# Two-branch cross-attention with output projection, bias and residual, in split float32r

A Trainium2 kernel in raw Bass, and a series of changes to it. Each change is traced through the code, then its result is given.

The kernel walks 16 tiles of 256 queries, each in 5 groups of 4 heads, and calls one tile and group a unit; a register loop runs pairs of tiles between an unrolled first and last pair. The tensor engine projects queries, computes rough scores for the maxima, scores, row sums and weighted values, and applies the output projection, with the operands of the query and output projections and of the scores split into high and low float32r parts. The scalar engine takes exponentials and high parts, the vector engine maxima, low parts and normalisation, the Pool engine subtractions and additions in SBUF, and the sync queue all DMAs. Buffers such as `q_stack`, `max_rows` and `scaled` have two slots chosen by unit parity, and the PSUM banks `a_ps` and `b_ps` alternate. Counting semaphores, with values computed from the unit number, order every transfer between engines.

## The inputs

The reference program's inputs, by name, type and shape:

~~~text
x: float32 [2, 2048, 640]
ctx_2048: float32 [2, 154, 1024]
L0_xattn_Wq: float32 [640, 640]
L0_xattn_Wk: float32 [640, 1024]
L0_xattn_Wv: float32 [640, 1024]
L0_xattn_Wk_ip: float32 [640, 1024]
L0_xattn_Wv_ip: float32 [640, 1024]
L0_xattn_Wo: float32 [640, 640]
L0_xattn_bo: float32 [640]
~~~

## The kernel

This version passes the check below.

~~~python
from contextlib import ExitStack
import numpy as np
import concourse.bass as bass
from concourse import mybir
ACT = mybir.ActivationFunctionType
ALU = mybir.AluOpType
AXIS = mybir.AxisListType
F32 = mybir.dt.float32
F32R = mybir.dt.float32r
P = 128
BATCHES, SEQ, C, CTX_C = 2, 2048, 640, 1024
HEADS, KEYS, BRANCHES = 20, 77, 2
D = C // HEADS
SCALE = float(np.float32(1.0) / np.sqrt(np.float32(D)))
GROUP = P // D
GROUPS = C // P
CTX_CHUNKS = CTX_C // P
N = 256
SUB = N // P
TILES = BATCHES * SEQ // N
STEPS = TILES // BATCHES
UNITS = TILES * GROUPS
BLK = GROUP * KEYS
SHIFT_ROW = 3 * D
STACK = SHIFT_ROW + BRANCHES
MAXES = SUB * BRANCHES
A_ITEMS = MAXES + 1
SPREAD_LAG = 5
OUT_LAG = 10
HALF = D // 2
WARM_UP = 7
PIECES = [(0, 1), (1, 2), (2, 4), (4, 6), (6, 8)]
DMA = 16
class Unit:
    def __init__(self, t, c):
        carry, c = divmod(c, GROUPS * BATCHES)
        self.t, self.c = t + carry, c
        self.batch, self.g = divmod(c, GROUPS)
        self.slot = c % 2
        self.fixed = isinstance(self.t, int)
    def plus(self, k):
        return Unit(self.t, self.c + k)
    def tile_plus(self, k):
        return Unit(self.t, self.c - self.g + k * GROUPS)
    def number(self, scale=1, plus=0):
        return self.t * (GROUPS * BATCHES * scale) + (self.c * scale + plus)
    def tile(self, scale=1, plus=0):
        return self.t * (BATCHES * scale) + (self.batch * scale + plus)
    def uses_of_slot(self, scale=1):
        return self.t * (GROUPS * BATCHES // 2 * scale) + (self.c // 2 + 1) * scale
    def exists(self):
        return not self.fixed or 0 <= self.t < STEPS
def wait(eng, sem, value):
    if not isinstance(value, int) or value > 0:
        eng.wait_ge(sem, value)
def build(nc, x_d, ctx_d, wq_d, wk_d, wv_d, wo_d, bo_d, out_d):
    with ExitStack() as stack:
        def sbuf(name, shape, dt=F32, scope=stack):
            return scope.enter_context(nc.sbuf_tensor(name, shape, dt))
        def psum(name):
            return stack.enter_context(nc.psum_tensor(name, [P, 512], F32))
        def sem(name):
            return stack.enter_context(nc.semaphore(name))
        wq_hi = sbuf("wq_hi", [P, GROUPS, C], F32R)
        wo_hi = sbuf("wo_hi", [P, GROUPS, C], F32R)
        with ExitStack() as raw:
            wq_raw = sbuf("wq_raw", [P, GROUPS, C], scope=raw)
            wo_raw = sbuf("wo_raw", [P, GROUPS, C], scope=raw)
        wq_lo = sbuf("wq_lo", [P, GROUPS, C], F32R)
        wo_lo = sbuf("wo_lo", [P, GROUPS, C], F32R)
        k_stack = sbuf("k_stack", [P, BRANCHES, HEADS, BATCHES, KEYS], F32R)
        k_diag = sbuf("k_diag", [P, BRANCHES, GROUPS, BATCHES, GROUP, KEYS], F32R)
        v = sbuf("v", [P, BRANCHES, BATCHES, C])
        bo = sbuf("bo", [P, GROUPS])
        ident = sbuf("ident", [P, P])
        sum_first = sbuf("sum_first", [P, D])
        sum_one = sbuf("sum_one", [P, 2 * D])
        low_rows = sbuf("low_rows", [P, 1])
        spread = sbuf("spread", [P, BRANCHES * GROUPS, GROUP, D], F32R)
        x_raw = sbuf("x_raw", [P, GROUPS, N])
        x_hi = sbuf("x_hi", [P, BATCHES, GROUPS, N], F32R)
        x_lo = sbuf("x_lo", [P, BATCHES, GROUPS, N], F32R)
        q_hi = sbuf("q_hi", [P, 2, N], F32R)
        q_stack = sbuf("q_stack", [P, 2, GROUP, N], F32R)
        row_max = sbuf("row_max", [P, 2, BRANCHES, GROUP, SUB])
        max_rows = sbuf("max_rows", [BRANCHES * SUB * GROUP, 2, P], F32R)
        with ExitStack() as before:
            stage = [sbuf(f"stage{i}", [P, CTX_CHUNKS * C], scope=before) for i in range(BRANCHES)]
            ctx = sbuf("ctx", [P, BRANCHES, CTX_CHUNKS, BATCHES, KEYS], scope=before)
        probs = sbuf("probs", [P, GROUP, BRANCHES * N])
        scaled = sbuf("scaled", [P, 2, BRANCHES * N])
        attn_hi = sbuf("attn_hi", [P, BATCHES, GROUPS, N], F32R)
        pv_sb = sbuf("pv_sb", [P, GROUPS, BRANCHES * N])
        attn_lo = sbuf("attn_lo", [P, BATCHES, GROUPS, N], F32R)
        res = sbuf("res", [P, GROUPS, N])
        inv = sbuf("inv", [P, N])
        inv_hi = sbuf("inv_hi", [P, N], F32R)
        inv_parts = sbuf("inv_parts", [P, N], F32R)
        y = sbuf("y", [P, 2, N])
        v_chan = [stage[0][:, (GROUP + 2) * BRANCHES * N + br * GROUPS * BATCHES * KEYS:][:, 0:GROUPS * BATCHES * KEYS]
                  .rearrange("p (g n) -> p g n", g=GROUPS) for br in range(BRANCHES)]
        q_ps = psum("q_ps")
        x_ps = psum("x_ps")
        a_ps = [psum("a_ps0"), psum("a_ps1")]
        b_ps = [psum("b_ps0"), psum("b_ps1")]
        pv_ps = psum("pv_ps")
        sum_ps = psum("sum_ps")
        x_loaded = sem("x_loaded")
        wq_loaded, wo_loaded = sem("wq_loaded"), sem("wo_loaded")
        bo_loaded = sem("bo_loaded")
        ctx_loaded = [[sem(f"ctx_loaded{br}_{n}") for n in range(len(PIECES))] for br in range(BRANCHES)]
        wk_loaded = [[sem(f"wk_loaded{br}_{n}") for n in range(len(PIECES))] for br in range(BRANCHES)]
        wv_loaded = [[sem(f"wv_loaded{br}_{n}") for n in range(len(PIECES))] for br in range(BRANCHES)]
        wq_hi_done, wq_lo_done = sem("wq_hi_done"), sem("wq_lo_done")
        wo_hi_done, wo_lo_done = sem("wo_hi_done"), sem("wo_lo_done")
        zeroed = sem("zeroed")
        consts = sem("consts")
        low_rows_done = sem("low_rows_done")
        shift_done = sem("shift_done")
        rows_picked = sem("rows_picked")
        k_acc = sem("k_acc")
        k_hi_done = sem("k_hi_done")
        k_lo_done = sem("k_lo_done")
        k_copied = [sem(f"k_copied{n}") for n in range(2)]
        v_acc = sem("v_acc")
        v_kept = [sem(f"v_kept{n}") for n in range(2)]
        v_turned = sem("v_turned")
        v_done = [sem(f"v_done{n}") for n in range(2)]
        v_zeroed = sem("v_zeroed")
        probs_zeroed = sem("probs_zeroed")
        x_hi_done, x_lo_done = sem("x_hi_done"), sem("x_lo_done")
        q_acc = sem("q_acc")
        q_hi_done = sem("q_hi_done")
        q_top_done = sem("q_top_done")
        q_low_done = sem("q_low_done")
        q_third = [sem(f"q_third{s}") for s in range(2)]
        a_ready, a_drained = sem("a_ready"), sem("a_drained")
        max_in = [sem(f"max_in{s}") for s in range(2)]
        b_ready, b_drained = sem("b_ready"), sem("b_drained")
        pv_ready = sem("pv_ready")
        pv_drained = sem("pv_drained")
        inv_done = sem("inv_done")
        sums_kept = sem("sums_kept")
        inv_spread = sem("inv_spread")
        out_ready = sem("out_ready")
        scaled_done = sem("scaled_done")
        y_done = sem("y_done")
        y_added = sem("y_added")
        last_added = sem("last_added")
        attn_done = sem("attn_done")
        attn_hi_done, attn_lo_done = sem("attn_hi_done"), sem("attn_lo_done")
        res_loaded = [sem(f"res_loaded{m}") for m in range(GROUPS)]
        stored = sem("stored")
        INV_STEPS = 3
        K_ITEMS = BRANCHES * GROUPS
        k_banks = [a_ps, b_ps]
        v_banks = [[pv_ps, sum_ps], b_ps]
        turn_banks = [x_ps, pv_ps, sum_ps]
        def group_cols(g):
            return slice(g // 2 * BATCHES * KEYS, (g // 2 + 1) * BATCHES * KEYS)
        LAST = Unit(STEPS - 1, GROUPS)
        last_out = [x_ps, pv_ps, x_ps, pv_ps, x_ps, *a_ps, *b_ps, q_ps]
        LAST_CHUNKS = [LAST.plus(m) for m in range(-GROUPS, GROUPS)]
        def last_place(c):
            return x_raw[:, c.g, :] if c.number() >= LAST.number() else res[:, c.g, :]
        block = stack.enter_context(nc.Block())
        def stages(emit):
            def pair(t):
                for c in range(GROUPS * BATCHES):
                    emit(Unit(t, c))
            pair(0)
            with emit.engine.Fori(1, STEPS - 1) as t:
                pair(t)
            pair(STEPS - 1)
        @block.sync
        def _(sp):
            def pieces(weights, br, loaded, with_ctx=False):
                w = stage[br][:].rearrange("p (k c) -> p k c", k=CTX_CHUNKS)
                for n, (first, end) in enumerate(PIECES):
                    if with_ctx:
                        sp.dma_start(ctx[:, br, first:end], ctx_d[:, br, first:end]).then_inc(ctx_loaded[br][n], DMA)
                    sp.dma_start(w[:, first:end], weights[br, :, first:end]).then_inc(loaded[br][n], DMA)
            pieces(wk_d, 0, wk_loaded, with_ctx=True)
            pieces(wk_d, 1, wk_loaded, with_ctx=True)
            sp.dma_start(wq_raw[:], wq_d).then_inc(wq_loaded, DMA)
            sp.dma_start(x_raw[:], x_d[0, 0]).then_inc(x_loaded, DMA)
            sp.dma_start(bo[:], bo_d).then_inc(bo_loaded, DMA)
            sp.wait_ge(k_acc, 1)
            pieces(wv_d, 0, wv_loaded)
            sp.wait_ge(k_acc, 2)
            pieces(wv_d, 1, wv_loaded)
            sp.dma_start(wo_raw[:], wo_d).then_inc(wo_loaded, DMA)
            sp.wait_ge(x_lo_done, 1)
            sp.dma_start(x_raw[:], x_d[0, 1]).then_inc(x_loaded, DMA)
            def maxima(u):
                wait(sp, a_drained, u.number(A_ITEMS, A_ITEMS))
                for br in range(BRANCHES):
                    sp.dma_start(q_stack[SHIFT_ROW + br:SHIFT_ROW + br + 1, u.slot].bitcast(F32),
                                 max_rows[br * SUB * GROUP:(br + 1) * SUB * GROUP, u.slot, :].bitcast(F32)
                                 ).then_inc(max_in[u.slot], DMA)
            def store(c):
                wait(sp, y_added, c.number(1, 1))
                sp.dma_start(out_d[c.t, c.batch, :, c.g, :], res[:, c.g, :]).then_inc(stored, DMA)
            def load_residual(c):
                wait(sp, stored, c.number(DMA, (1 - GROUPS) * DMA))
                if c.fixed and c.number() == 0:
                    sp.wait_ge(v_acc, BRANCHES)
                sp.dma_start(res[:, c.g, :], x_d[c.t, c.batch, :, c.g, :]).then_inc(res_loaded[c.g], DMA)
            def third_block(u):
                wait(sp, q_top_done, u.number(1, 1))
                sp.dma_start(q_stack[2 * D:3 * D, u.slot].bitcast(F32),
                             q_stack[0:D, u.slot].bitcast(F32)).then_inc(q_third[u.slot], DMA)
            def emit(u):
                ahead = u.tile_plus(2)
                if u.plus(1).exists():
                    maxima(u.plus(1))
                if u.plus(2).exists():
                    third_block(u.plus(2))
                if u.plus(-OUT_LAG).exists():
                    store(u.plus(-OUT_LAG))
                if u.plus(GROUPS - OUT_LAG).exists():
                    load_residual(u.plus(GROUPS - OUT_LAG))
                if u.g == 2 and ahead.exists():
                    wait(sp, x_lo_done, u.tile(1, 2))
                    sp.dma_start(x_raw[:], x_d[ahead.t, ahead.batch]).then_inc(x_loaded, DMA)
            third_block(Unit(0, 0))
            maxima(Unit(0, 0))
            third_block(Unit(0, 1))
            emit.engine = sp
            stages(emit)
            for n, c in enumerate(LAST_CHUNKS):
                sp.wait_ge(last_added, n + 1)
                sp.dma_start(out_d[c.t, c.batch, :, c.g, :], last_place(c)).then_inc(stored, DMA)
            sp.wait_ge(stored, TILES * GROUPS * DMA)
        @block.gpsimd
        def _(pool):
            nc.gpsimd.memset(ident[:], 0.0).then_inc(consts, 1)
            pool.wait_ge(consts, 1)
            nc.gpsimd.affine_select(out=ident[:], in_=ident[:], compare_op=ALU.not_equal, fill=1.0, base=0,
                                    pattern=[[-1, P]], channel_multiplier=1).then_inc(consts, 1)
            nc.gpsimd.memset(sum_one[:], 0.0).then_inc(consts, 1)
            nc.gpsimd.memset(sum_first[:], 1.0).then_inc(consts, 1)
            pool.wait_ge(consts, 4)
            nc.gpsimd.memset(sum_one[:, D - 1:2 * D:HALF], 1.0).then_inc(consts, 1)
            for c in (0, HALF):
                nc.gpsimd.memset(sum_first[:, c + 1:c + BRANCHES * GROUPS], 0.0).then_inc(consts, 1)
            nc.gpsimd.memset(k_diag[:, 1].bitcast(F32), 0.0).then_inc(zeroed, 1)
            nc.gpsimd.memset(spread[:].bitcast(F32), 0.0).then_inc(consts, 1)
            for step, row in enumerate((0, HALF)):
                pool.wait_ge(consts, 8 + step)
                nc.gpsimd.affine_select(out=spread[:], in_=spread[:], compare_op=ALU.not_equal, fill=1.0, base=-row,
                                        pattern=[[-1, BRANCHES * GROUPS], [-D, GROUP], [0, D]],
                                        channel_multiplier=1).then_inc(consts, 1)
            def split_x(u):
                wait(pool, x_hi_done, u.tile(1, 1))
                nc.gpsimd.tensor_tensor(x_lo[:, u.batch], x_raw[:], x_hi[:, u.batch].bitcast(F32),
                                        ALU.subtract).then_inc(x_lo_done, 1)
            def add_branches(u):
                wait(pool, scaled_done, u.number(1, 1))
                s = u.slot
                nc.gpsimd.tensor_tensor(scaled[:, s, 0:N], scaled[:, s, 0:N], scaled[:, s, N:2 * N],
                                        ALU.add).then_inc(attn_done, 1)
            def attn_low(u):
                wait(pool, attn_hi_done, u.number(1, 1))
                nc.gpsimd.tensor_tensor(attn_lo[:, u.batch, u.g, :], scaled[:, u.slot, 0:N], attn_hi[:, u.batch, u.g, :].bitcast(F32),
                                        ALU.subtract).then_inc(attn_lo_done, 1)
            def add_residual(c):
                wait(pool, y_done, c.number(1, 1))
                wait(pool, res_loaded[c.g], c.tile(DMA, DMA))
                nc.gpsimd.tensor_tensor(res[:, c.g, :], y[:, c.slot, :], res[:, c.g, :], ALU.add).then_inc(y_added, 1)
            def emit(u):
                ahead, norm, chunk = u.tile_plus(1), u.plus(-1 - SPREAD_LAG), u.plus(-OUT_LAG)
                if norm.exists():
                    add_branches(norm)
                    attn_low(norm)
                if u.g == 1 and ahead.exists() and not (u.fixed and u.number() == 1):
                    split_x(ahead)
                if chunk.exists():
                    add_residual(chunk)
            split_x(Unit(0, 0))
            split_x(Unit(0, GROUPS))
            emit.engine = pool
            stages(emit)
            add_branches(LAST.plus(-1))
            attn_low(LAST.plus(-1))
            add_branches(LAST)
            for g in range(GROUPS):
                if g + 1 < GROUPS:
                    add_branches(LAST.plus(g + 1))
                attn_low(LAST.plus(g))
        @block.scalar
        def _(act):
            def q_high(u):
                wait(act, q_acc, u.number(1, 1))
                wait(act, a_ready, u.number(A_ITEMS, -A_ITEMS))
                wait(act, q_low_done, u.number(1, -1))
                nc.scalar.activation(q_hi[:, u.slot, :], q_ps[:, 0:N], ACT.Copy).then_inc(q_hi_done, 1)
            def q_top(u, heads):
                wait(act, b_ready, u.number(GROUP, -GROUP))
                wait(act, q_hi_done, u.number(1, 1))
                for j in heads:
                    done = nc.scalar.activation(q_stack[0:D, u.slot, j, :],
                                                q_hi[j * D:(j + 1) * D, u.slot, :].bitcast(F32), ACT.Copy)
                    if j == GROUP - 1:
                        done.then_inc(q_top_done, 1)
            def exp(u, j):
                wait(act, b_ready, u.number(GROUP, j + 1))
                if j == 0:
                    wait(act, pv_ready, u.number())
                nc.scalar.activation(probs[0:KEYS, j, :], b_ps[j % 2][0:KEYS, :], ACT.Exp).then_inc(b_drained, 1)
            def keep_pv(u):
                wait(act, pv_ready, u.number(1, 1))
                wait(act, scaled_done, u.number(1, 1 - SPREAD_LAG))
                nc.scalar.activation(pv_sb[:, u.g, :], pv_ps[:], ACT.Copy).then_inc(pv_drained, 1)
            def split_x(u):
                wait(act, x_loaded, u.tile(DMA, DMA))
                wait(act, q_acc, u.number(1, -GROUPS))
                nc.scalar.activation(x_hi[:, u.batch], x_raw[:], ACT.Copy).then_inc(x_hi_done, 1)
            def keep_sums(u):
                wait(act, pv_ready, u.number(1, GROUPS))
                wait(act, inv_done, u.tile(INV_STEPS))
                nc.scalar.activation(inv[:], sum_ps[:, 0:N], ACT.Copy).then_inc(sums_kept, 1)
            def add_bias(c):
                wait(act, out_ready, c.number(1, 1))
                nc.scalar.activation(y[:, c.slot, :], x_ps[:, 0:N], ACT.Identity, bias=bo[:, c.g:c.g + 1]).then_inc(y_done, 1)
            def attn_high(u):
                wait(act, attn_done, u.number(1, 1))
                nc.scalar.activation(attn_hi[:, u.batch, u.g, :], scaled[:, u.slot, 0:N], ACT.Copy).then_inc(attn_hi_done, 1)
            def emit(u):
                before, ahead, nxt = u.tile_plus(-1), u.tile_plus(2), u.plus(2)
                norm, chunk = u.plus(-1 - SPREAD_LAG), u.plus(-OUT_LAG)
                exp(u, 0)
                exp(u, 1)
                if u.plus(-1).exists():
                    keep_pv(u.plus(-1))
                if u.g == 0 and before.exists():
                    keep_sums(before)
                exp(u, 2)
                if norm.exists():
                    attn_high(norm)
                exp(u, 3)
                if nxt.exists():
                    q_high(nxt)
                    q_top(nxt, range(GROUP))
                if chunk.exists():
                    add_bias(chunk)
                if u.g == GROUPS - 1 and ahead.exists():
                    split_x(ahead)
                if u.fixed and u.number() == 0:
                    split_x(Unit(0, GROUPS))
                if u.fixed and u.number() in range(GROUPS):
                    weight_high(wo_hi[:, u.g], wo_raw[:, u.g], wo_loaded, wo_hi_done)
            def weight_high(hi, raw, loaded, done):
                act.wait_ge(loaded, DMA)
                nc.scalar.activation(hi, raw, ACT.Copy).then_inc(done, 1)
            def keys_high(item):
                br, g = divmod(item, GROUPS)
                act.wait_ge(k_acc, br + 1)
                if g >= 2:
                    act.wait_ge(k_lo_done, item - 1)
                for j in range(GROUP):
                    rows = slice(j * D, (j + 1) * D)
                    done = nc.scalar.activation(
                        k_diag[rows, br, g, :, j, :],
                        k_banks[br][g % 2][rows, group_cols(g)].rearrange("p (b n) -> p b n", b=BATCHES),
                        ACT.Copy, scale=SCALE)
                done.then_inc(k_hi_done, 1)
                act.wait_ge(k_hi_done, item + 1)
                for j in range(GROUP):
                    nc.scalar.activation(k_stack[0:D, br, g * GROUP + j],
                                         k_diag[j * D:(j + 1) * D, br, g, :, j, :].bitcast(F32),
                                         ACT.Copy).then_inc(k_copied[0], 1)
            def keep_v(br):
                act.wait_ge(v_acc, br + 1)
                nc.scalar.activation(v_chan[br][:, 0::2],
                                     v_banks[br][0][:, 0:3 * BATCHES * KEYS].rearrange("p (g n) -> p g n", g=3),
                                     ACT.Copy).then_inc(v_kept[0], 1)
            def place_v(item):
                br, g = divmod(item, GROUPS)
                act.wait_ge(v_turned, item + 1)
                nc.scalar.activation(v[0:KEYS, br, :, g * P:(g + 1) * P],
                                     turn_banks[item % 3][0:KEYS, 0:BATCHES * P].rearrange("p (b c) -> p b c", b=BATCHES),
                                     ACT.Copy).then_inc(v_done[0], 1)
            act.wait_ge(consts, 2)
            act.wait_ge(shift_done, 1)
            for br in range(BRANCHES):
                nc.scalar.activation(k_stack[SHIFT_ROW:STACK, br], k_stack[SHIFT_ROW:STACK, br].bitcast(F32), ACT.Copy,
                                     scale=ident[SHIFT_ROW:STACK, SHIFT_ROW + br:SHIFT_ROW + br + 1]).then_inc(rows_picked, 1)
            act.wait_ge(zeroed, 2)
            for item in range(GROUPS):
                keys_high(item)
            weight_high(wq_hi[:], wq_raw[:], wq_loaded, wq_hi_done)
            split_x(Unit(0, 0))
            for item in range(GROUPS, K_ITEMS):
                keys_high(item)
            keep_v(0)
            q_high(Unit(0, 0))
            q_top(Unit(0, 0), range(GROUP))
            act.wait_ge(v_zeroed, 1)
            for item in range(0, GROUPS, 2):
                place_v(item)
            keep_v(1)
            q_high(Unit(0, 1))
            for item in range(GROUPS + 1, K_ITEMS, 2):
                place_v(item)
            q_top(Unit(0, 1), range(GROUP))
            act.wait_ge(probs_zeroed, 1)
            act.wait_ge(bo_loaded, DMA)
            emit.engine = act
            stages(emit)
            keep_pv(LAST.plus(GROUPS - 1))
            keep_sums(LAST)
            for g in range(-1, GROUPS):
                attn_high(LAST.plus(g))
        @block.vector
        def _(dve):
            nc.vector.memset(k_diag[:, 0].bitcast(F32), 0.0).then_inc(zeroed, 1)
            nc.vector.memset(k_stack[SHIFT_ROW:STACK].bitcast(F32), -1.0).then_inc(shift_done, 1)
            nc.vector.memset(v[64:P], 0.0).then_inc(v_zeroed, 1)
            dve.wait_ge(consts, 2)
            nc.vector.tensor_reduce(low_rows[:], ident[:].rearrange("p (j d) -> p j d", j=GROUP)[:, :, HALF:], AXIS.XY,
                                    ALU.add, negate=True).then_inc(low_rows_done, 1)
            def weight_low(hi, raw, lo, hi_done, count, done):
                dve.wait_ge(hi_done, count)
                nc.vector.tensor_tensor(lo, raw, hi.bitcast(F32), ALU.subtract).then_inc(done, 1)
            def q_low(u):
                wait(dve, q_hi_done, u.number(1, 1))
                wait(dve, b_ready, u.number(GROUP, -GROUP))
                for j in range(GROUP):
                    rows = slice(j * D, (j + 1) * D)
                    done = nc.vector.tensor_tensor(q_stack[D:2 * D, u.slot, j, :], q_ps[rows, 0:N],
                                                   q_hi[rows, u.slot, :].bitcast(F32), ALU.subtract)
                done.then_inc(q_low_done, 1)
            def max_piece(u, k):
                item = u.number(A_ITEMS, k)
                sub, br = divmod(k, BRANCHES)
                wait(dve, a_ready, u.number(A_ITEMS, k + 1))
                bank = a_ps[(u.c * A_ITEMS + k) % 2]
                nc.vector.tensor_reduce(row_max[:, u.slot, br, :, sub],
                                        bank[:, 0:BLK].rearrange("p (j n) -> p j n", j=GROUP), AXIS.X,
                                        ALU.max).then_inc(a_drained, 1)
            def max_turned(u):
                wait(dve, a_ready, u.number(A_ITEMS, A_ITEMS))
                wait(dve, max_in[u.slot], u.uses_of_slot(BRANCHES * DMA) - BRANCHES * DMA)
                nc.vector.tensor_copy(max_rows[:, u.slot, :],
                                      a_ps[(u.c * A_ITEMS + MAXES) % 2][0:BRANCHES * SUB * GROUP, 0:P]).then_inc(a_drained, 1)
            def invert_sums(u):
                wait(dve, sums_kept, u.tile(1, 1))
                nc.vector.reciprocal(inv[:], inv[:]).then_inc(inv_done, 1)
                wait(dve, inv_spread, u.number())
                wait(dve, inv_done, u.tile(INV_STEPS, 1))
                nc.vector.tensor_copy(inv_hi[:], inv[:]).then_inc(inv_done, 1)
                wait(dve, inv_done, u.tile(INV_STEPS, 2))
                nc.vector.scalar_tensor_tensor(out=inv_parts[:], in0=inv_hi[:].bitcast(F32), scalar=low_rows[:],
                                               in1=inv[:], op0=ALU.mult, op1=ALU.add).then_inc(inv_done, 1)
            def normalise(u, bank=x_ps):
                wait(dve, inv_spread, u.number(1, 1))
                wait(dve, pv_drained, u.number(1, 1))
                wait(dve, attn_lo_done, u.number(1, -1))
                nc.vector.tensor_tensor(scaled[:, u.slot, :], bank[:], pv_sb[:, u.g, :],
                                        ALU.mult).then_inc(scaled_done, 1)
            def finish_last(n):
                c = LAST_CHUNKS[n]
                dve.wait_ge(out_ready, c.number(1, 1))
                if c.number() < LAST.number():
                    dve.wait_ge(res_loaded[c.g], c.tile(DMA, DMA))
                nc.vector.scalar_tensor_tensor(out=last_place(c), in0=last_out[n][:, 0:N], scalar=bo[:, c.g:c.g + 1],
                                               in1=last_place(c), op0=ALU.add, op1=ALU.add).then_inc(last_added, 1)
            def emit(u):
                norm, nxt = u.plus(-1 - SPREAD_LAG), u.plus(1)
                if norm.exists():
                    normalise(norm)
                if nxt.exists():
                    for k in range(MAXES):
                        max_piece(nxt, k)
                    max_turned(nxt)
                if u.g == 0 and u.tile_plus(-1).exists():
                    invert_sums(u.tile_plus(-1))
                if u.plus(2).exists():
                    q_low(u.plus(2))
                if u.fixed and u.number() in range(GROUPS):
                    weight_low(wo_hi[:, u.g], wo_raw[:, u.g], wo_lo[:, u.g], wo_hi_done, u.g + 1, wo_lo_done)
            def keys_low(item):
                br, g = divmod(item, GROUPS)
                dve.wait_ge(k_hi_done, item + 1)
                for j in range(GROUP):
                    rows = slice(j * D, (j + 1) * D)
                    done = nc.vector.scalar_tensor_tensor(
                        out=k_stack[2 * D:3 * D, br, g * GROUP + j],
                        in0=k_banks[br][g % 2][rows, group_cols(g)].rearrange("p (b n) -> p b n", b=BATCHES),
                        scalar=SCALE, in1=k_diag[rows, br, g, :, j, :].bitcast(F32), op0=ALU.mult, op1=ALU.subtract)
                done.then_inc(k_lo_done, 1)
                for j in range(GROUP):
                    nc.vector.tensor_copy(k_stack[D:2 * D, br, g * GROUP + j],
                                          k_diag[j * D:(j + 1) * D, br, g, :, j, :].bitcast(F32)).then_inc(k_copied[1], 1)
            def keep_v(br):
                dve.wait_ge(v_acc, br + 1)
                nc.vector.tensor_copy(v_chan[br][:, 1::2],
                                      v_banks[br][1][:, 0:2 * BATCHES * KEYS].rearrange("p (g n) -> p g n", g=2)
                                      ).then_inc(v_kept[1], 1)
            def place_v(item):
                br, g = divmod(item, GROUPS)
                dve.wait_ge(v_turned, item + 1)
                nc.vector.tensor_copy(v[0:KEYS, br, :, g * P:(g + 1) * P],
                                      turn_banks[item % 3][0:KEYS, 0:BATCHES * P].rearrange("p (b c) -> p b c", b=BATCHES)
                                      ).then_inc(v_done[1], 1)
            for item in range(GROUPS):
                keys_low(item)
            weight_low(wq_hi[:], wq_raw[:], wq_lo[:], wq_hi_done, 1, wq_lo_done)
            for item in range(GROUPS, K_ITEMS):
                keys_low(item)
            keep_v(0)
            q_low(Unit(0, 0))
            nc.vector.memset(probs[64:P], 0.0).then_inc(probs_zeroed, 1)
            for k in range(MAXES):
                max_piece(Unit(0, 0), k)
            dve.wait_ge(v_zeroed, 1)
            max_turned(Unit(0, 0))
            for item in range(1, GROUPS, 2):
                place_v(item)
            keep_v(1)
            place_v(GROUPS)
            q_low(Unit(0, 1))
            for item in range(GROUPS + 2, K_ITEMS, 2):
                place_v(item)
            dve.wait_ge(bo_loaded, DMA)
            dve.wait_ge(low_rows_done, 1)
            emit.engine = dve
            stages(emit)
            normalise(LAST.plus(-1))
            invert_sums(LAST)
            finish_last(0)
            normalise(LAST, sum_ps)
            for n in (1, 2):
                finish_last(n)
            for g in (1, 2, 3):
                normalise(LAST.plus(g), sum_ps)
                if g + 2 < GROUPS:
                    finish_last(g + 2)
            normalise(LAST.plus(4), sum_ps)
            for n in range(GROUPS, 2 * GROUPS):
                finish_last(n)
        @block.tensor
        def _(pe):
            PASSES = 3
            def three_pass(out, hi, lo, moving_hi, moving_lo):
                passes = [(hi, moving_hi), (lo, moving_hi), (hi, moving_lo)]
                steps = [(*p, k) for p in passes for k in range(GROUPS - 1)] + [(*p, GROUPS - 1) for p in passes]
                for n, (w, m, k) in enumerate(steps):
                    yield lambda w=w, m=m, k=k, n=n: nc.tensor.matmul(
                        out, w(k), m(k), start=(n == 0), stop=(n == len(steps) - 1), skip_group_check=True)
            def project_q(u):
                cols = slice(u.g * P, (u.g + 1) * P)
                steps = list(three_pass(q_ps[:, 0:N], lambda k: wq_hi[:, k, cols], lambda k: wq_lo[:, k, cols],
                                        lambda k: x_hi[:, u.batch, k, :], lambda k: x_lo[:, u.batch, k, :]))
                def first():
                    if u.g == 0:
                        wait(pe, x_lo_done, u.tile(1, 1))
                    wait(pe, q_low_done, u.number())
                    steps[0]()
                return [first, *steps[1:-1], lambda: steps[-1]().then_inc(q_acc, 1)]
            def max_scores(u, k):
                sub, br = divmod(k, BRANCHES)
                if k == 0:
                    wait(pe, q_hi_done, u.number(1, 1))
                wait(pe, a_drained, u.number(A_ITEMS, k - 1))
                nc.tensor.matmul(a_ps[(u.c * A_ITEMS + k) % 2][:, 0:BLK], q_hi[:, u.slot, sub * P:(sub + 1) * P],
                                 k_diag[:, br, u.g, u.batch].rearrange("p j n -> p (j n)"),
                                 start=True, stop=True).then_inc(a_ready, 1)
            def turn_maxima(u):
                wait(pe, a_drained, u.number(A_ITEMS, MAXES))
                nc.tensor.transpose(a_ps[(u.c * A_ITEMS + MAXES) % 2][0:BRANCHES * SUB * GROUP, 0:P],
                                    row_max[:, u.slot].rearrange("p r j s -> p (r j s)"), ident[:]).then_inc(a_ready, 1)
            def scores(u, j):
                if j == 0:
                    wait(pe, q_low_done, u.number(1, 1))
                    wait(pe, q_third[u.slot], u.uses_of_slot(DMA))
                    wait(pe, max_in[u.slot], u.uses_of_slot(BRANCHES * DMA))
                wait(pe, b_drained, u.number(GROUP, j - 1))
                for br in range(BRANCHES):
                    done = nc.tensor.matmul(b_ps[j % 2][0:KEYS, br * N:(br + 1) * N],
                                            k_stack[0:STACK, br, u.g * GROUP + j, u.batch, :],
                                            q_stack[0:STACK, u.slot, j, :], start=True, stop=True)
                done.then_inc(b_ready, 1)
            def row_sums(u):
                wait(pe, b_drained, u.number(GROUP, GROUP))
                if u.g == 0:
                    wait(pe, sums_kept, u.tile())
                if u.fixed and u.number() == 0:
                    for n in range(2):
                        pe.wait_ge(v_done[n], K_ITEMS // 2)
                for br in range(BRANCHES):
                    c = BRANCHES * u.g + br
                    first = c == 0
                    for j in range(GROUP):
                        nc.tensor.matmul(sum_ps[j * D:(j + 1) * D, 0:N],
                                         sum_first[:] if first else sum_one[:, D - 1 - c:2 * D - 1 - c],
                                         probs[:, j, br * N:(br + 1) * N], start=first,
                                         stop=(c == BRANCHES * GROUPS - 1), skip_group_check=True)
            def weigh_values(u):
                wait(pe, pv_drained, u.number())
                for br in range(BRANCHES):
                    for j in range(GROUP):
                        h = u.g * GROUP + j
                        done = nc.tensor.matmul(pv_ps[j * D:(j + 1) * D, br * N:(br + 1) * N],
                                                v[:, br, u.batch, h * D:(h + 1) * D],
                                                probs[:, j, br * N:(br + 1) * N], start=True, stop=True)
                done.then_inc(pv_ready, 1)
            def spread_matmuls(u, bank):
                for br in range(BRANCHES):
                    sel = spread[:, BRANCHES * u.g + br].rearrange("p j d -> p (j d)")
                    done = nc.tensor.matmul(bank[:, br * N:(br + 1) * N], sel, inv_parts[:], start=True, stop=True)
                done.then_inc(inv_spread, 1)
            def spread_inverse(u):
                if u.g == 0:
                    wait(pe, inv_done, u.tile(INV_STEPS, INV_STEPS))
                wait(pe, scaled_done, u.number())
                wait(pe, y_done, u.number(1, 1 + SPREAD_LAG - OUT_LAG))
                spread_matmuls(u, x_ps)
            def project_out(c, bank=x_ps):
                cols = slice(c.g * P, (c.g + 1) * P)
                steps = list(three_pass(bank[:, 0:N], lambda k: wo_hi[:, k, cols], lambda k: wo_lo[:, k, cols],
                                        lambda k: attn_hi[:, c.batch, k, :], lambda k: attn_lo[:, c.batch, k, :]))
                needs = {0: (attn_hi_done, GROUPS - 1), 2 * (GROUPS - 1): (attn_lo_done, GROUPS - 1),
                         PASSES * (GROUPS - 1): (attn_hi_done, GROUPS), PASSES * GROUPS - 1: (attn_lo_done, GROUPS)}
                def run(n):
                    if n == 0 and not (c.fixed and c.number() > LAST_CHUNKS[0].number()):
                        wait(pe, scaled_done, c.number(1, OUT_LAG - SPREAD_LAG))
                    elif n == 0 and c.g == 1:
                        pe.wait_ge(pv_drained, UNITS)
                    elif n == 0:
                        pe.wait_ge(last_added, c.g - 1)
                    if c.g == 0 and n in needs:
                        part, count = needs[n]
                        wait(pe, part, c.number(1, count))
                    done = steps[n]()
                    if n == len(steps) - 1:
                        done.then_inc(out_ready, 1)
                return [lambda n=n: run(n) for n in range(len(steps))]
            def end_last_tiles():
                def spread_last(g):
                    if g == 0:
                        pe.wait_ge(inv_done, LAST.tile(INV_STEPS, INV_STEPS))
                    else:
                        pe.wait_ge(scaled_done, LAST.number(1, g))
                    spread_matmuls(LAST.plus(g), sum_ps)
                def grow(k):
                    pe.wait_ge(attn_hi_done, LAST.number(1, k + 1))
                    chunks = [(bank[:, 0:N], slice(m * P, (m + 1) * P)) for m, bank in enumerate(last_out[GROUPS:])]
                    for out, cols in chunks:
                        for w in (wo_hi, wo_lo):
                            nc.tensor.matmul(out, w[:, k, cols], attn_hi[:, LAST.batch, k, :],
                                             start=(k == 0 and w is wo_hi), stop=False, skip_group_check=True)
                    pe.wait_ge(attn_lo_done, LAST.number(1, k + 1))
                    for out, cols in chunks:
                        done = nc.tensor.matmul(out, wo_hi[:, k, cols], attn_lo[:, LAST.batch, k, :], start=False,
                                                stop=(k == GROUPS - 1), skip_group_check=True)
                        if k == GROUPS - 1:
                            done.then_inc(out_ready, 1)
                def chunk(n):
                    run(project_out(LAST_CHUNKS[n], last_out[n]))
                chunk(0)
                chunk(1)
                spread_last(0)
                chunk(2)
                spread_last(1)
                chunk(3)
                spread_last(2)
                grow(0)
                chunk(4)
                spread_last(3)
                grow(1)
                spread_last(4)
                for k in range(2, GROUPS):
                    grow(k)
            def run(steps):
                for step in steps:
                    step()
            def emit(u):
                nxt, norm, chunk = u.plus(1), u.plus(-SPREAD_LAG), u.plus(-OUT_LAG)
                q = project_q(u.plus(2)) if u.plus(2).exists() else []
                def find_max(k):
                    if nxt.exists():
                        max_scores(nxt, k) if k < MAXES else turn_maxima(nxt)
                find_max(0)
                find_max(1)
                scores(u, 0)
                scores(u, 1)
                run(q[:7])
                find_max(2)
                scores(u, 2)
                find_max(3)
                run(q[7:9])
                scores(u, 3)
                run(q[9:12])
                find_max(MAXES)
                run(q[12:])
                if chunk.exists():
                    run(project_out(chunk))
                row_sums(u)
                if norm.exists() and norm.g > 0:
                    spread_inverse(norm)
                weigh_values(u)
                if norm.exists() and norm.g == 0:
                    spread_inverse(norm)
                if u.fixed and u.number() == OUT_LAG - 1:
                    pe.wait_ge(wo_lo_done, GROUPS)
            def project_ctx(banks, weights_loaded, br, chunks, done_sem):
                w = stage[br][:].rearrange("p (k c) -> p k c", k=CTX_CHUNKS)
                for k in chunks:
                    for n, (first, _) in enumerate(PIECES):
                        if k == first:
                            pe.wait_ge(ctx_loaded[br][n], DMA)
                            pe.wait_ge(weights_loaded[br][n], DMA)
                    for g in range(GROUPS):
                        done = nc.tensor.matmul(banks[g % 2][:, group_cols(g)], w[:, k, g * P:(g + 1) * P],
                                                ctx[:, br, k].rearrange("p b n -> p (b n)"), start=(k == 0 and g < 2),
                                                stop=(k == CTX_CHUNKS - 1), skip_group_check=True)
                    if k == CTX_CHUNKS - 1:
                        done.then_inc(done_sem, 1)
            def turn_v(item):
                br, g = divmod(item, GROUPS)
                pe.wait_ge(v_kept[g % 2], br + 1)
                if item >= 3:
                    pe.wait_ge(v_done[(item - 3) % 2], (item - 3) // 2 + 1)
                for b in range(BATCHES):
                    done = nc.tensor.transpose(turn_banks[item % 3][0:KEYS, b * P:(b + 1) * P],
                                               v_chan[br][:, g, b * KEYS:(b + 1) * KEYS], ident[:])
                done.then_inc(v_turned, 1)
            pe.wait_ge(consts, 2)
            for _ in range(WARM_UP):
                nc.tensor.matmul(x_ps[:, 0:P], ident[:], ident[:], start=True, stop=True)
            for br in range(BRANCHES):
                project_ctx(k_banks[br], wk_loaded, br, range(CTX_CHUNKS), k_acc)
            project_ctx(v_banks[0], wv_loaded, 0, range(CTX_CHUNKS), v_acc)
            pe.wait_ge(wq_lo_done, 1)
            for step in project_q(Unit(0, 0)):
                step()
            pe.wait_ge(k_lo_done, K_ITEMS)
            pe.wait_ge(consts, 10)
            first = Unit(0, 0)
            for chunks, between in (
                    (range(0, 4), [lambda: max_scores(first, 0), lambda: max_scores(first, 1)]),
                    (range(4, 5), [lambda: max_scores(first, 2), lambda: max_scores(first, 3)]),
                    (range(5, 6), [lambda: turn_maxima(first), lambda: turn_v(0), lambda: turn_v(1)]),
                    (range(6, 7), [lambda: turn_v(2), lambda: turn_v(3), lambda: turn_v(4)]),
                    (range(7, 8), project_q(Unit(0, 1)))):
                project_ctx(v_banks[1], wv_loaded, 1, chunks, v_acc)
                for step in between:
                    step()
            for item in range(GROUPS, K_ITEMS):
                turn_v(item)
            for n in range(2):
                pe.wait_ge(k_copied[n], K_ITEMS * GROUP)
            pe.wait_ge(rows_picked, BRANCHES)
            emit.engine = pe
            stages(emit)
            end_last_tiles()
def kernel(x, ctx_2048, L0_xattn_Wq, L0_xattn_Wk, L0_xattn_Wv, L0_xattn_Wk_ip, L0_xattn_Wv_ip, L0_xattn_Wo, L0_xattn_bo):
    import concourse.bacc as bacc
    from concourse.bass_utils import run_bass_kernel_spmd
    def chunked(w):
        w = np.asarray(w)
        return np.ascontiguousarray(w.T.reshape(w.shape[1] // P, P, w.shape[0]).transpose(1, 0, 2))
    x = np.asarray(x)
    ctx = np.asarray(ctx_2048)
    arrays = {
        "x_in": np.ascontiguousarray(x.reshape(BATCHES, STEPS, N, GROUPS, P).transpose(1, 0, 4, 3, 2)),
        "ctx_in": np.ascontiguousarray(ctx.reshape(BATCHES, BRANCHES, KEYS, CTX_CHUNKS, P).transpose(4, 1, 3, 0, 2)),
        "wq_in": chunked(L0_xattn_Wq),
        "wk_in": np.stack([chunked(L0_xattn_Wk), chunked(L0_xattn_Wk_ip)]),
        "wv_in": np.stack([chunked(L0_xattn_Wv), chunked(L0_xattn_Wv_ip)]),
        "wo_in": chunked(L0_xattn_Wo),
        "bo_in": np.ascontiguousarray(np.asarray(L0_xattn_bo).reshape(GROUPS, P).T),
    }
    nc = bacc.Bacc("TRN2", target_bir_lowering=False, num_devices=1)
    args = [nc.dram_tensor(name, a.shape, mybir.dt.from_np(a.dtype), kind="ExternalInput").ap()
            for name, a in arrays.items()]
    out = nc.dram_tensor("y_out", (STEPS, BATCHES, P, GROUPS, N), F32, kind="ExternalOutput").ap()
    build(nc, *args, out)
    y = run_bass_kernel_spmd(nc, [arrays], core_ids=[0]).results[0]["y_out"]
    return np.ascontiguousarray(y.transpose(1, 0, 4, 3, 2)).reshape(BATCHES, SEQ, C)
~~~

## The check

Each version is built for the chip and then run in the instruction-level simulator with its race detector on. The run must end, and the outputs must be finite and agree with the reference within bounds. A version can fail by a data race (a PSUM bank conflict among them), a semaphore race, a deadlock, NaN or inf, wrong values, a read of memory that it has not written, or a refusal by the build. The simulator fills memory that was never written with NaN and refuses most reads of bytes that still belong to an earlier tile.

## Change 1, to the kernel above

~~~diff
--- before.py
+++ after.py
@@ -432,7 +432,6 @@
                                                    q_hi[rows, u.slot, :].bitcast(F32), ALU.subtract)
                 done.then_inc(q_low_done, 1)
             def max_piece(u, k):
-                item = u.number(A_ITEMS, k)
                 sub, br = divmod(k, BRANCHES)
                 wait(dve, a_ready, u.number(A_ITEMS, k + 1))
                 bank = a_ps[(u.c * A_ITEMS + k) % 2]
@@ -441,7 +440,7 @@
                                         ALU.max).then_inc(a_drained, 1)
             def max_turned(u):
                 wait(dve, a_ready, u.number(A_ITEMS, A_ITEMS))
-                wait(dve, max_in[u.slot], u.uses_of_slot(BRANCHES * DMA) - BRANCHES * DMA)
+                wait(dve, max_in[u.slot], u.uses_of_slot(DMA) - DMA)
                 nc.vector.tensor_copy(max_rows[:, u.slot, :],
                                       a_ps[(u.c * A_ITEMS + MAXES) % 2][0:BRANCHES * SUB * GROUP, 0:P]).then_inc(a_drained, 1)
             def invert_sums(u):
~~~

The change lowers the count that `max_turned` on the vector engine awaits on `max_in` from `BRANCHES * DMA` to `DMA` per earlier use of the slot, and drops the local `item` from `max_piece`. Two things are to be checked: whether both earlier DMAs out of `max_rows` in that slot have finished before `tensor_copy` overwrites it, and whether nothing in `max_piece` reads `item`.

`maxima` issues `BRANCHES` = 2 DMAs per unit, each adding 16 to `max_in[u.slot]`, so one use of a slot is worth 32. For unit 2, in slot 0, `u.uses_of_slot(DMA) - DMA` is 16, half of what unit 0 delivers. Ahead of it stands `wait(dve, a_ready, u.number(A_ITEMS, A_ITEMS))`, 15 for unit 2, and the fifteenth increment is that unit's `turn_maxima`.

The tensor engine issues this transpose in `emit` of unit 1, behind `scores(u, 0)` of unit 0, which waits for `max_in[0]` at 32. The Trainium skill, "TensorE: Matmul & The Clock Gate", has matmuls start and complete in program order. So `a_ready` at 5n + 5 implies the full count of unit n - 2, and the weaker wait finds both DMAs already done. Units 0 and 1 have value 0 and issue no wait. `tensor_copy` overwrites rows that have been read.

In `max_piece` the wait uses `u.number(A_ITEMS, k + 1)`, the bank `(u.c * A_ITEMS + k) % 2`, and the output index `br` and `sub`. Nothing reads `item`, so its removal alters no instruction.

Verdict: it passes the check.

Result: the version passed the check.

## Change 2, on top of change 1

~~~diff
--- before.py
+++ after.py
@@ -174,19 +174,22 @@
             pair(STEPS - 1)
         @block.sync
         def _(sp):
-            def pieces(weights, br, loaded, with_ctx=False):
+            def pieces(weights, br, loaded, parts=range(len(PIECES)), with_ctx=False):
                 w = stage[br][:].rearrange("p (k c) -> p k c", k=CTX_CHUNKS)
-                for n, (first, end) in enumerate(PIECES):
+                for n in parts:
+                    first, end = PIECES[n]
                     if with_ctx:
                         sp.dma_start(ctx[:, br, first:end], ctx_d[:, br, first:end]).then_inc(ctx_loaded[br][n], DMA)
                     sp.dma_start(w[:, first:end], weights[br, :, first:end]).then_inc(loaded[br][n], DMA)
             pieces(wk_d, 0, wk_loaded, with_ctx=True)
             pieces(wk_d, 1, wk_loaded, with_ctx=True)
+            sp.wait_ge(k_acc, 1)
+            pieces(wv_d, 0, wv_loaded, range(3))
             sp.dma_start(wq_raw[:], wq_d).then_inc(wq_loaded, DMA)
+            pieces(wv_d, 0, wv_loaded, range(3, 4))
             sp.dma_start(x_raw[:], x_d[0, 0]).then_inc(x_loaded, DMA)
+            pieces(wv_d, 0, wv_loaded, range(4, len(PIECES)))
             sp.dma_start(bo[:], bo_d).then_inc(bo_loaded, DMA)
-            sp.wait_ge(k_acc, 1)
-            pieces(wv_d, 0, wv_loaded)
             sp.wait_ge(k_acc, 2)
             pieces(wv_d, 1, wv_loaded)
             sp.dma_start(wo_raw[:], wo_d).then_inc(wo_loaded, DMA)
@@ -194,10 +197,8 @@
             sp.dma_start(x_raw[:], x_d[0, 1]).then_inc(x_loaded, DMA)
             def maxima(u):
                 wait(sp, a_drained, u.number(A_ITEMS, A_ITEMS))
-                for br in range(BRANCHES):
-                    sp.dma_start(q_stack[SHIFT_ROW + br:SHIFT_ROW + br + 1, u.slot].bitcast(F32),
-                                 max_rows[br * SUB * GROUP:(br + 1) * SUB * GROUP, u.slot, :].bitcast(F32)
-                                 ).then_inc(max_in[u.slot], DMA)
+                sp.dma_start(q_stack[SHIFT_ROW:STACK, u.slot].bitcast(F32),
+                             max_rows[:, u.slot, :].bitcast(F32)).then_inc(max_in[u.slot], DMA)
             def store(c):
                 wait(sp, y_added, c.number(1, 1))
                 sp.dma_start(out_d[c.t, c.batch, :, c.g, :], res[:, c.g, :]).then_inc(stored, DMA)
@@ -365,6 +366,8 @@
                         k_banks[br][g % 2][rows, group_cols(g)].rearrange("p (b n) -> p b n", b=BATCHES),
                         ACT.Copy, scale=SCALE)
                 done.then_inc(k_hi_done, 1)
+            def keys_top(item):
+                br, g = divmod(item, GROUPS)
                 act.wait_ge(k_hi_done, item + 1)
                 for j in range(GROUP):
                     nc.scalar.activation(k_stack[0:D, br, g * GROUP + j],
@@ -387,12 +390,17 @@
                 nc.scalar.activation(k_stack[SHIFT_ROW:STACK, br], k_stack[SHIFT_ROW:STACK, br].bitcast(F32), ACT.Copy,
                                      scale=ident[SHIFT_ROW:STACK, SHIFT_ROW + br:SHIFT_ROW + br + 1]).then_inc(rows_picked, 1)
             act.wait_ge(zeroed, 2)
-            for item in range(GROUPS):
+            text_items, ip_items = range(GROUPS), range(GROUPS, K_ITEMS)
+            for item in text_items:
+                keys_high(item)
+            for item in text_items:
+                keys_top(item)
+            for item in ip_items:
                 keys_high(item)
             weight_high(wq_hi[:], wq_raw[:], wq_loaded, wq_hi_done)
             split_x(Unit(0, 0))
-            for item in range(GROUPS, K_ITEMS):
-                keys_high(item)
+            for item in ip_items:
+                keys_top(item)
             keep_v(0)
             q_high(Unit(0, 0))
             q_top(Unit(0, 0), range(GROUP))
@@ -432,6 +440,7 @@
                                                    q_hi[rows, u.slot, :].bitcast(F32), ALU.subtract)
                 done.then_inc(q_low_done, 1)
             def max_piece(u, k):
+                item = u.number(A_ITEMS, k)
                 sub, br = divmod(k, BRANCHES)
                 wait(dve, a_ready, u.number(A_ITEMS, k + 1))
                 bank = a_ps[(u.c * A_ITEMS + k) % 2]
@@ -489,6 +498,8 @@
                         in0=k_banks[br][g % 2][rows, group_cols(g)].rearrange("p (b n) -> p b n", b=BATCHES),
                         scalar=SCALE, in1=k_diag[rows, br, g, :, j, :].bitcast(F32), op0=ALU.mult, op1=ALU.subtract)
                 done.then_inc(k_lo_done, 1)
+            def keys_second(item):
+                br, g = divmod(item, GROUPS)
                 for j in range(GROUP):
                     nc.vector.tensor_copy(k_stack[D:2 * D, br, g * GROUP + j],
                                           k_diag[j * D:(j + 1) * D, br, g, :, j, :].bitcast(F32)).then_inc(k_copied[1], 1)
@@ -503,11 +514,16 @@
                 nc.vector.tensor_copy(v[0:KEYS, br, :, g * P:(g + 1) * P],
                                       turn_banks[item % 3][0:KEYS, 0:BATCHES * P].rearrange("p (b c) -> p b c", b=BATCHES)
                                       ).then_inc(v_done[1], 1)
-            for item in range(GROUPS):
+            text_items, ip_items = range(GROUPS), range(GROUPS, K_ITEMS)
+            for item in text_items:
+                keys_low(item)
+            for item in text_items:
+                keys_second(item)
+            for item in ip_items:
                 keys_low(item)
             weight_low(wq_hi[:], wq_raw[:], wq_lo[:], wq_hi_done, 1, wq_lo_done)
-            for item in range(GROUPS, K_ITEMS):
-                keys_low(item)
+            for item in ip_items:
+                keys_second(item)
             keep_v(0)
             q_low(Unit(0, 0))
             nc.vector.memset(probs[64:P], 0.0).then_inc(probs_zeroed, 1)
@@ -574,7 +590,7 @@
                 if j == 0:
                     wait(pe, q_low_done, u.number(1, 1))
                     wait(pe, q_third[u.slot], u.uses_of_slot(DMA))
-                    wait(pe, max_in[u.slot], u.uses_of_slot(BRANCHES * DMA))
+                    wait(pe, max_in[u.slot], u.uses_of_slot(DMA))
                 wait(pe, b_drained, u.number(GROUP, j - 1))
                 for br in range(BRANCHES):
                     done = nc.tensor.matmul(b_ps[j % 2][0:KEYS, br * N:(br + 1) * N],
~~~

The change merges the two DMAs of `maxima` into one with matching `max_in` counts, splits the key copies into `keys_top` and `keys_second`, and issues `wv_d` loads earlier. Two things are to be checked: whether the merged DMA's element order puts each row of `max_rows` at its place in `q_stack[SHIFT_ROW:STACK]`, and whether the new `keys_high` and `keys_low` orders satisfy each other's `k_hi_done` and `k_lo_done` waits.

The rearrangement `"p r j s -> p (r j s)"` makes row 8r + 2j + s of `max_rows` the maxima of branch r, head j, half s. Element p of that row has flat position (8r + 2j + s) × 128 + p. In `q_stack[SHIFT_ROW:STACK, u.slot]`, shape 2 × 4 × 256, position 1024r + 256j + 128s + p is the same number, so every row lands at its place. One DMA adds 16 per use, and `scores` and `max_turned` both count 16 per use.

The scalar engine runs `keys_high` 0–4, `keys_top` 0–4, `keys_high` 5–9, then `weight_high`. The vector engine runs `keys_low` 0–4, `keys_second` 0–4, `keys_low` 5–9, then `weight_low`. `keys_high(9)` needs `k_lo_done` 8, thus `keys_low(7)`, which needs `k_hi_done` 8 from `keys_high(7)`; every such pair steps back two items, which also separates readers of one bank. Each `keys_second` follows the `keys_low` that waited for its item, and both `k_copied` counts reach 40.

The `wv_d` loads into `stage[0]` remain behind `sp.wait_ge(k_acc, 1)`, after its last key matmul.

Verdict: it passes the check.

Result: the version passed the check.

## Change 3, on top of change 2

~~~diff
--- before.py
+++ after.py
@@ -197,8 +197,10 @@
             sp.dma_start(x_raw[:], x_d[0, 1]).then_inc(x_loaded, DMA)
             def maxima(u):
                 wait(sp, a_drained, u.number(A_ITEMS, A_ITEMS))
-                sp.dma_start(q_stack[SHIFT_ROW:STACK, u.slot].bitcast(F32),
-                             max_rows[:, u.slot, :].bitcast(F32)).then_inc(max_in[u.slot], DMA)
+                for br in range(BRANCHES):
+                    sp.dma_start(q_stack[SHIFT_ROW + br:SHIFT_ROW + br + 1, u.slot].bitcast(F32),
+                                 max_rows[br * SUB * GROUP:(br + 1) * SUB * GROUP, u.slot, :].bitcast(F32)
+                                 ).then_inc(max_in[u.slot], DMA)
             def store(c):
                 wait(sp, y_added, c.number(1, 1))
                 sp.dma_start(out_d[c.t, c.batch, :, c.g, :], res[:, c.g, :]).then_inc(stored, DMA)
@@ -366,8 +368,6 @@
                         k_banks[br][g % 2][rows, group_cols(g)].rearrange("p (b n) -> p b n", b=BATCHES),
                         ACT.Copy, scale=SCALE)
                 done.then_inc(k_hi_done, 1)
-            def keys_top(item):
-                br, g = divmod(item, GROUPS)
                 act.wait_ge(k_hi_done, item + 1)
                 for j in range(GROUP):
                     nc.scalar.activation(k_stack[0:D, br, g * GROUP + j],
@@ -390,17 +390,12 @@
                 nc.scalar.activation(k_stack[SHIFT_ROW:STACK, br], k_stack[SHIFT_ROW:STACK, br].bitcast(F32), ACT.Copy,
                                      scale=ident[SHIFT_ROW:STACK, SHIFT_ROW + br:SHIFT_ROW + br + 1]).then_inc(rows_picked, 1)
             act.wait_ge(zeroed, 2)
-            text_items, ip_items = range(GROUPS), range(GROUPS, K_ITEMS)
-            for item in text_items:
-                keys_high(item)
-            for item in text_items:
-                keys_top(item)
-            for item in ip_items:
+            for item in range(GROUPS):
                 keys_high(item)
             weight_high(wq_hi[:], wq_raw[:], wq_loaded, wq_hi_done)
             split_x(Unit(0, 0))
-            for item in ip_items:
-                keys_top(item)
+            for item in range(GROUPS, K_ITEMS):
+                keys_high(item)
             keep_v(0)
             q_high(Unit(0, 0))
             q_top(Unit(0, 0), range(GROUP))
@@ -590,7 +585,7 @@
                 if j == 0:
                     wait(pe, q_low_done, u.number(1, 1))
                     wait(pe, q_third[u.slot], u.uses_of_slot(DMA))
-                    wait(pe, max_in[u.slot], u.uses_of_slot(DMA))
+                    wait(pe, max_in[u.slot], u.uses_of_slot(BRANCHES * DMA))
                 wait(pe, b_drained, u.number(GROUP, j - 1))
                 for br in range(BRANCHES):
                     done = nc.tensor.matmul(b_ps[j % 2][0:KEYS, br * N:(br + 1) * N],
~~~

The change returns `maxima` to two DMAs and `scores` to a count of `BRANCHES * DMA`, and folds `keys_top` back into `keys_high`, leaving the vector engine's code alone. Two things are to be checked: whether both DMAs out of `max_rows` are finished before `max_turned` rewrites that slot, and whether the scalar and vector queues, now ordered differently around `weight_high` and `weight_low`, can both advance.

`maxima` again adds 2 × 16 = 32 to `max_in[u.slot]` per use, and `scores` waits for 32 per use. `max_turned` keeps `u.uses_of_slot(DMA) - DMA`, which is 16 for unit 2. Its preceding wait asks `a_ready` for 5n + 5, raised by `turn_maxima` of unit n. The tensor engine issues that in `emit` of unit n - 1, behind `scores` of unit n - 2, whose wait covers both DMAs of the slot's previous use. Matmuls complete in issue order, so both reads of `max_rows` are over before `tensor_copy`.

The scalar engine now runs `keys_high` 0–4, `weight_high`, `split_x`, `keys_high` 5–9. `weight_high` waits for `wq_loaded` and `split_x` for `x_loaded`; its `q_acc` value is -5, so no wait is issued. The sync queue issues both loads after `k_acc` 1.

The vector engine runs `keys_low` 5–9 ahead of `weight_low`. `keys_low(5)` waits for `k_hi_done` 6, `keys_high(7)` for `k_lo_done` 6, and so on to `keys_low(9)` at 10. `wq_hi_done` is 1 by then, so `weight_low` and `keys_second` 5–9 proceed.

Verdict: it passes the check.

Result: the version passed the check.

## Change 4, to the kernel above

~~~diff
--- before.py
+++ after.py
@@ -174,19 +174,21 @@
             pair(STEPS - 1)
         @block.sync
         def _(sp):
-            def pieces(weights, br, loaded, with_ctx=False):
+            def pieces(weights, br, loaded, parts=range(len(PIECES)), with_ctx=False):
                 w = stage[br][:].rearrange("p (k c) -> p k c", k=CTX_CHUNKS)
-                for n, (first, end) in enumerate(PIECES):
+                for n in parts:
+                    first, end = PIECES[n]
                     if with_ctx:
                         sp.dma_start(ctx[:, br, first:end], ctx_d[:, br, first:end]).then_inc(ctx_loaded[br][n], DMA)
                     sp.dma_start(w[:, first:end], weights[br, :, first:end]).then_inc(loaded[br][n], DMA)
             pieces(wk_d, 0, wk_loaded, with_ctx=True)
             pieces(wk_d, 1, wk_loaded, with_ctx=True)
+            sp.wait_ge(k_acc, 1)
+            pieces(wv_d, 0, wv_loaded, range(3))
             sp.dma_start(wq_raw[:], wq_d).then_inc(wq_loaded, DMA)
             sp.dma_start(x_raw[:], x_d[0, 0]).then_inc(x_loaded, DMA)
+            pieces(wv_d, 0, wv_loaded, range(3, len(PIECES)))
             sp.dma_start(bo[:], bo_d).then_inc(bo_loaded, DMA)
-            sp.wait_ge(k_acc, 1)
-            pieces(wv_d, 0, wv_loaded)
             sp.wait_ge(k_acc, 2)
             pieces(wv_d, 1, wv_loaded)
             sp.dma_start(wo_raw[:], wo_d).then_inc(wo_loaded, DMA)
@@ -277,7 +279,17 @@
                     split_x(ahead)
                 if chunk.exists():
                     add_residual(chunk)
+            def keys_top(item):
+                br, g = divmod(item, GROUPS)
+                pool.wait_ge(k_hi_done, item + 1)
+                for j in range(GROUP):
+                    nc.gpsimd.tensor_copy(k_stack[0:D, br, g * GROUP + j],
+                                          k_diag[j * D:(j + 1) * D, br, g, :, j, :].bitcast(F32)).then_inc(k_copied[0], 1)
+            for item in range(GROUPS + 1):
+                keys_top(item)
             split_x(Unit(0, 0))
+            for item in range(GROUPS + 1, K_ITEMS):
+                keys_top(item)
             split_x(Unit(0, GROUPS))
             emit.engine = pool
             stages(emit)
@@ -365,11 +377,6 @@
                         k_banks[br][g % 2][rows, group_cols(g)].rearrange("p (b n) -> p b n", b=BATCHES),
                         ACT.Copy, scale=SCALE)
                 done.then_inc(k_hi_done, 1)
-                act.wait_ge(k_hi_done, item + 1)
-                for j in range(GROUP):
-                    nc.scalar.activation(k_stack[0:D, br, g * GROUP + j],
-                                         k_diag[j * D:(j + 1) * D, br, g, :, j, :].bitcast(F32),
-                                         ACT.Copy).then_inc(k_copied[0], 1)
             def keep_v(br):
                 act.wait_ge(v_acc, br + 1)
                 nc.scalar.activation(v_chan[br][:, 0::2],
@@ -387,11 +394,11 @@
                 nc.scalar.activation(k_stack[SHIFT_ROW:STACK, br], k_stack[SHIFT_ROW:STACK, br].bitcast(F32), ACT.Copy,
                                      scale=ident[SHIFT_ROW:STACK, SHIFT_ROW + br:SHIFT_ROW + br + 1]).then_inc(rows_picked, 1)
             act.wait_ge(zeroed, 2)
-            for item in range(GROUPS):
+            for item in range(GROUPS + 1):
                 keys_high(item)
             weight_high(wq_hi[:], wq_raw[:], wq_loaded, wq_hi_done)
             split_x(Unit(0, 0))
-            for item in range(GROUPS, K_ITEMS):
+            for item in range(GROUPS + 1, K_ITEMS):
                 keys_high(item)
             keep_v(0)
             q_high(Unit(0, 0))
@@ -504,10 +511,10 @@
                 nc.vector.tensor_copy(v[0:KEYS, br, :, g * P:(g + 1) * P],
                                       turn_banks[item % 3][0:KEYS, 0:BATCHES * P].rearrange("p (b c) -> p b c", b=BATCHES)
                                       ).then_inc(v_done[1], 1)
-            for item in range(GROUPS):
+            for item in range(GROUPS + 1):
                 keys_low(item)
             weight_low(wq_hi[:], wq_raw[:], wq_lo[:], wq_hi_done, 1, wq_lo_done)
-            for item in range(GROUPS, K_ITEMS):
+            for item in range(GROUPS + 1, K_ITEMS):
                 keys_low(item)
             keep_v(0)
             q_low(Unit(0, 0))
~~~

The change moves the copies into `k_stack[0:D]` from the scalar engine to `nc.gpsimd.tensor_copy` in `keys_top`, shifts one key item ahead of the `wq` split, and loads `wv_d` earlier. Two things are to be checked: whether the Pool engine may copy rows `j * D` onward of `k_diag` to partitions `0:D`, and whether `keys_top` and `split_x` wait in an order the scalar engine can satisfy.

For `j` = 1, `keys_top` reads `k_diag` partitions 32–63 and writes 0–31, the slices of Pool cores 0 and 1, so core 0 reads 32–47. Earlier on the queue stands the last `affine_select` on `spread`, over all 128 partitions, in which core 2 reads 32–47. It raises `consts` to 10, and the Pool's last wait there, `pool.wait_ge(consts, 8 + step)`, asks for 9. `k_hi_done` 1 rests on `consts` 2, `shift_done` 1, `zeroed` 2 and `k_acc` 1, none of which needs that tenth increment.

The Trainium skill, "GPSIMD Engine Reference", states that consecutive Pool instructions are no barrier: a core starts the next once its own share is done. Core 0 can enter the copy while core 2 still reads 32–47 for the select. Two cores read the same 16 partitions unordered, which the race detector reports as a data race.

The waits themselves can be met: `keys_high` 0–5 precede the scalar `split_x(Unit(0, 0))`, as `keys_top` 0–5 precede the Pool's. That Pool `split_x` also follows copies from 96–127 without awaiting `k_copied[0]`, but it stands later on the queue.

Verdict: it fails with a data race.

Result: the version failed with a data race.

~~~text
RaceCondition: Serialization hazard (Pool instruction with Q7 core 2 reading SBUF partitions 32-47 then Pool instruction with Q7 core 0 reading SBUF partitions 32-47): the earlier instruction is Pool instruction #16 and engine Pool is only synchronized with Pool instructions through #15 when the current instruction issues; two Q7 cores both reading, or both writing, the same 16 SBUF partitions at the same time can corrupt data and hang the Pool engine (seen on trn2 hardware). Make the Pool engine wait for the earlier instruction's completion before it issues the current one.
Earlier instruction:
[cut]
~~~

## Change 5, to the kernel above

~~~diff
--- before.py
+++ after.py
@@ -575,7 +575,7 @@
                 if j == 0:
                     wait(pe, q_low_done, u.number(1, 1))
                     wait(pe, q_third[u.slot], u.uses_of_slot(DMA))
-                    wait(pe, max_in[u.slot], u.uses_of_slot(BRANCHES * DMA))
+                    wait(pe, max_in[u.slot], u.uses_of_slot(DMA))
                 wait(pe, b_drained, u.number(GROUP, j - 1))
                 for br in range(BRANCHES):
                     done = nc.tensor.matmul(b_ps[j % 2][0:KEYS, br * N:(br + 1) * N],
~~~

The change lowers the count that `scores` on the tensor engine awaits on `max_in` from `BRANCHES * DMA` to `DMA` per use of the slot. Two things are to be checked: whether both rows of `q_stack[SHIFT_ROW:STACK]` for the unit have landed before the matmuls read them, and whether the wait in `max_turned` still keeps `max_rows` intact until both DMAs have read it.

For unit 0, `maxima` issues one DMA into row 96 of `q_stack` and one into row 97, each with `.then_inc(max_in[u.slot], DMA)`, taking `max_in[0]` from 0 to 32. `scores(u, 0)` now waits for `u.uses_of_slot(DMA)`, 16. Its other waits are `q_low_done`, raised by the vector engine, and `q_third[0]`, raised by a DMA issued before this pair. Neither orders the pair.

The matmuls for both branches read `q_stack[0:STACK]`, rows 0–97. A count of 16 can come from the first DMA with row 97 missing, or from the second with row 96 missing. The Trainium skill, "DMA: Bandwidth & Descriptors", adds that engine completions of two DMAs sharing a semaphore mix, so 16 can stand with neither row whole. The wait does not determine which DMA met it: a semaphore race.

`max_turned` still waits for 32 per earlier use. For unit 2 only unit 0's pair can supply it, since unit 2's own DMAs wait for `a_drained` 15. `max_rows` stays intact, and the fault lies in `scores`.

Verdict: it fails with a semaphore race.

Result: the version failed with a semaphore race.

~~~text
SemaphoreRace: PE (I-3256) waits for semaphore $166 max_in0 >= 16, which can be met by SP (I-93) (incremented it to 16) and also by SP (I-94) (incremented it to 32): on hardware the wait may pass after either.
~~~

## Change 6, to the kernel above

~~~diff
--- before.py
+++ after.py
@@ -733,14 +733,14 @@
             for br in range(BRANCHES):
                 project_ctx(k_banks[br], wk_loaded, br, range(CTX_CHUNKS), k_acc)
             project_ctx(v_banks[0], wv_loaded, 0, range(CTX_CHUNKS), v_acc)
-            pe.wait_ge(wq_lo_done, 1)
-            for step in project_q(Unit(0, 0)):
-                step()
             pe.wait_ge(k_lo_done, K_ITEMS)
             pe.wait_ge(consts, 10)
             first = Unit(0, 0)
+            def wq_is_split():
+                pe.wait_ge(wq_lo_done, 1)
             for chunks, between in (
-                    (range(0, 4), [lambda: max_scores(first, 0), lambda: max_scores(first, 1)]),
+                    (range(0, 1), [wq_is_split, *project_q(first)]),
+                    (range(1, 4), [lambda: max_scores(first, 0), lambda: max_scores(first, 1)]),
                     (range(4, 5), [lambda: max_scores(first, 2), lambda: max_scores(first, 3)]),
                     (range(5, 6), [lambda: turn_maxima(first), lambda: turn_v(0), lambda: turn_v(1)]),
                     (range(6, 7), [lambda: turn_v(2), lambda: turn_v(3), lambda: turn_v(4)]),
~~~

The change moves the first `project_q`, with its wait on `wq_lo_done`, behind the `k_lo_done` and `consts` waits and the first chunk of the second value projection. Two things are to be checked: whether `k_lo_done` can reach `K_ITEMS` and `wv_loaded[1][0]` can arrive without `q_acc`, and whether the accumulation open in `b_ps` is undisturbed by the matmuls into `q_ps`.

`k_lo_done` is raised by `keys_low` 0–9, which wait on `k_hi_done` from `keys_high`, which waits on `k_acc` and `k_lo_done`. Between items 4 and 5 the scalar engine runs `weight_high` on `wq_loaded` and `split_x(Unit(0, 0))`, whose `q_acc` value is -5 and issues no wait. The vector engine runs `weight_low` on `wq_hi_done`. `q_high`, which does need `q_acc`, follows `keys_high(9)`. On the sync queue `pieces(wv_d, 1, wv_loaded)` stands behind `k_acc` 1 and 2. So `k_lo_done` 10 and `wv_loaded[1][0]` arrive without `q_acc`, and `wq_lo_done` is already 1.

Chunk 0 opens sums in both `b_ps` banks with `start=(k == 0 and g < 2)`, and later chunks add. Each PSUM tensor is 512 F32 values, 2 KiB, one bank. The start of `project_q` clears written-bits in the bank of `q_ps` alone, so the open sums survive.

`range(0, 1)` and `range(1, 4)` cover the former four chunks with each piece's wait at its first index. `max_scores(first, 0)` still waits for `q_hi_done` 1, behind the `q_acc` increment.

Verdict: it passes the check.

Result: the version passed the check.
